# Linear attention, channel mix, grouped attention and feed-forward with layer norms

A Trainium2 kernel in raw Bass, and a series of changes to it. Each change is traced through the code, then its result is given.

Each trip of the batch loop `Fori(0, NB)` walks the same list `order` on every engine, and each engine has a branch for the steps it takes part in. The Tensor engine fills PSUM banks and raises `filled`; the Scalar and Vector engines evacuate them after `full`, GpSimd does scaling and the power for the norms, and the sync engine moves data to and from DRAM. SBUF scratch is reused, mostly in two halves picked by an index modulo 2, with named semaphores `S[...]` whose expected count `at` computes from the trip number. Constants are built before the loops and counted on `c_pool`, `c_act` and `c_dve`. Each layer norm is an add, `bn_stats` and `bn_aggr` on the Vector engine, a reciprocal root on GpSimd, and a final scaling on the Vector engine.

## The inputs

The reference program's inputs, by name, type and shape:

~~~text
L0_attn_x: float32 [16, 1024, 256]
L0_attn_W_Q: float32 [512, 256]
L0_attn_W_K: float32 [512, 256]
L0_attn_W_V: float32 [512, 256]
L0_attn_W_g_w: float32 [512, 256]
L0_attn_W_g_b: float32 [512]
L0_attn_W_O: float32 [256, 512]
L0_attn_decay_log: float32 [8]
L0_ffn_W_r: float32 [256, 256]
L0_ffn_W_k: float32 [256, 256]
L0_ffn_W_v: float32 [256, 256]
L0_ffn_mu_r: float32 [256]
L0_ffn_mu_k: float32 [256]
L1_attn_Wq: float32 [256, 256]
L1_attn_bq: float32 [256]
L1_attn_Wk: float32 [256, 64]
L1_attn_bk: float32 [64]
L1_attn_Wv: float32 [256, 64]
L1_attn_bv: float32 [64]
L1_attn_Wo: float32 [256, 256]
L1_attn_bo: float32 [256]
L1_ffn_W1: float32 [256, 1024]
L1_ffn_b1: float32 [1024]
L1_ffn_quantum_phases: float32 [1024]
L1_ffn_quantum_weights_real: float32 [1024]
L1_ffn_quantum_weights_imag: float32 [1024]
L1_ffn_W2: float32 [1024, 256]
L1_ffn_b2: float32 [256]
~~~

## The kernel

This version passes the check below. Parts that the changes do not touch are left out, as marked.

~~~python
from contextlib import ExitStack
import numpy as np
import concourse.bass as bass
from concourse import mybir
F32 = mybir.dt.float32
BF16 = mybir.dt.bfloat16
ACT = mybir.ActivationFunctionType
ALU = mybir.AluOpType
AX = mybir.AxisListType
P = 128
T = 1024
D = 256
KD = D // P
HALF = 512
TT = HALF // P
NT = T // P
H0, DK = 8, 64
NP0 = H0 * DK // P
WIN = DK + 1
KV, GR, HD = 4, 4, 16
NF = 1024 // P
KSTACK = 99
LN_EPS = 1e-5
DEN_EPS = 1e-6
MAGIC = 12582912.0
TWO_PI = 6.283185307179586
TURN = 6.2831850
PI_A, PI_B = 6.28125, 0.0019350051879882812
PI_C = TWO_PI - PI_A - PI_B
# ... lines 30 to 130 left out
RING = ("xt", "g", "v", "q", "k", "kn", "yt", "w", "x1", "kf", "rv", "x2", "pq", "pk", "pv", "wo", "x3", "h", "w2")
# ... lines 132 to 167 left out
def program(nc, A, out):
    NB = A["x"].shape[0]
# ... lines 170 to 172 left out
    with ctx:
        def sb(name, shape, dt=F32):
            return ctx.enter_context(nc.sbuf_tensor(name, shape, dt))
# ... lines 176 to 185 left out
        S = {n: ctx.enter_context(nc.semaphore(n)) for n in per}
        filled = [ctx.enter_context(nc.semaphore(f"filled{b}")) for b in range(8)]
        loads = ctx.enter_context(nc.semaphore("constants_loaded"))
        c_pool = ctx.enter_context(nc.semaphore("c_pool"))
        c_act = ctx.enter_context(nc.semaphore("c_act"))
        c_dve = ctx.enter_context(nc.semaphore("c_dve"))
        START = {"ln_step": per["ln_step"], "out": per["out"]}
        def at(b, name, n):
            return b * per[name] + START.get(name, 0) + n
# ... lines 195 to 200 left out
        w_f1 = sb("w_f1", [P, KD, NF * P])
        w_f2 = sb("w_f2", [P, NF, D])
        ident = sb("ident", [P, P])
        decay = sb("decay", [P, H0, P])
        q_pow = sb("q_pow", [P, NP0, P])
        k_pow = sb("k_pow", [P, H0])
        c_pow = sb("c_pow", [P, NP0])
        gate_bias = sb("gate_bias", [P, H0 * DK])
        bo_row = sb("bo_row", [P, D])
        b2_row = sb("b2_row", [P, D])
        bv_row = sb("bv_row", [P, KV * HD])
        cols = sb("cols", [P, 64])
        bq, bk = cols[:, 0:2], cols[0:64, 2:3]
        mu, om = cols[:, 4:8], cols[:, 8:12]
        f_b1, f_turn, f_coef = cols[:, 16:24], cols[:, 24:32], cols[:, 32:40]
        minus_half = cols[:, 40:41]
        lg_pair = cols[:, 44:48]
        lg = cols[:, 48:56]
        x_in = sb("x_in", [P, NT, D])
        xn = sb("xn", [P, NT, D])
        r_a = sb("r_a", [P, KD, T + 1])
        x1T, x3T = r_a, r_a
        r_b = sb("r_b", [P, KD * T])
        x0T = r_b[:, 0:KD * HALF].rearrange("p (k n) -> p k n", k=KD)
        x2T = r_b[:, :].rearrange("p (k n) -> p k n", k=KD)
        O_T, R_T = r_b[:, 0:T], r_b[:, T:2 * T]
        r1 = sb("r1", [P, 8192])
        Qs = r1[:, 0:2048].rearrange("p (a n) -> p a n", a=NP0)
        KT = r1[:, 2048:4096].rearrange("p (a n) -> p a n", a=NP0)
        gate = r1[:, 4096:6144].rearrange("p (t n) -> p t n", t=TT)
        Kn = r1[:, 6144:8192].rearrange("p (c a n) -> p c a n", c=TT, a=NP0)
# ... lines 232 to 270 left out
        ps = [ctx.enter_context(nc.psum_tensor(f"bank{b}", [P, HALF], F32)) for b in range(4, 8)]
        ps03 = ctx.enter_context(nc.psum_tensor("banks", [P, 4, HALF], F32))
# ... lines 273 to 276 left out
        def nth(key):
            return order_of[key[0]].index(key)
# ... lines 279 to 309 left out
        def take(pe, b, key):
            for last, turn in plan[key][1]:
                s, n = given_back(last)
                if turn:
                    pe.wait_ge(S[s], at(b, s, n))
                elif s in START:
                    pe.wait_ge(S[s], at(b, s, n - per[s]))
        def full(eng, b, key):
            banks, _, n = plan[key]
            eng.wait_ge(filled[banks[0]], b * uses[banks[0]] + n + 1)
            return [bank[k] for k in banks]
        def fills(key):
            return filled[plan[key][0][0]]
        def two_heads(window):
            return window.rearrange("p (w n) -> p w n", w=3)[:, 0:3:2, :]
        q_dram = nc.dram_tensor("q_scratch", [3, D, T], BF16).ap()
        k_dram = nc.dram_tensor("k_scratch", [3, KV * HD, T], BF16).ap()
        r_dram = nc.dram_tensor("r_scratch", [GR, T], F32).ap()
        x_v = A["x"].rearrange("b (t p) d -> b p t d", p=P)
        out_v = out.rearrange("b (t p) d -> b p t d", p=P)
        def ln_index(key):
            if key[0] == "wo":
                return 16 + key[1]
            return {"w": 0, "rv": 8, "w2": 24}[key[0]] + TT * key[1] + key[2]
        block = ctx.enter_context(nc.Block())
        N_LOADS = 30
        N_C_ACT, N_C_DVE = 18, 25
        back, ahead1, left = r4[:, 0:P], r4[:, P:2 * P], r4[:, 2 * P:2 * P + 1]
        def tmp(n):
            return r4[:, 272 + 8 * n:280 + 8 * n]
        @block.sync
        def _(sp):
            def load(dst, src):
                sp.dma_start(dst, src, allow_slow_non_contiguous=True).then_inc(loads, 16)
            for j, n in enumerate(("wq", "wk", "wv", "wg")):
                load(w_in[:, j], A[n].rearrange("(k p) n -> p k n", p=P))
# ... lines 346 to 366 left out
            load(lg, A["dl"].partition_broadcast(P))
            sp.wait_ge(c_pool, 3)
            for i in range(3):
                load(k_stack[96 + i:97 + i, :, :].rearrange("i k n -> i (k n)").rearrange("i (p n) -> i p n", p=32), m_parts[:, i, :])
            def fill_queries(b, g):
                for r, i in enumerate((0, 1, 2, 0, 1, 0)):
                    sp.dma_start(q_stack[16 * r:16 * r + 16, g % 2],
                                 q_dram[i, 64 * g:64 * g + 64, :].rearrange("(h d) n -> d h n", d=HD)).then_inc(S["qs%d" % (g % 2)], 16)
            with sp.Fori(0, NB) as b:
                sp.wait_ge(S["ln_step"], at(b, "ln_step", 2 * NT - 1 - per["ln_step"]))
                sp.dma_start(x_in[:], x_v[b]).then_inc(S["x_in"], 16)
                for key in order:
# ... lines 379 to 405 left out
                            sp.wait_ge(S["on"], at(b, "on", g))
                        for h in range(GR):
                            sp.dma_start(R_T[32 * h:32 * h + 32, :], r_dram[h, :].partition_broadcast(32)).then_inc(S["r_in"], 16)
        @block.gpsimd
        def _(pool):
            g = nc.gpsimd
            g.memset(ident[:], 0.0).then_inc(c_pool, 1)
            g.memset(m_parts[:], 1.0).then_inc(c_pool, 1)
            pool.wait_ge(c_pool, 2)
            g.affine_select(out=ident[:], in_=ident[:], compare_op=ALU.not_equal, fill=1.0, base=0,
                            pattern=[[-1, P]], channel_multiplier=1).then_inc(c_pool, 1)
            g.iota(back, pattern=[[1, P]], base=0, channel_multiplier=-1, allow_small_or_imprecise_dtypes=True).then_inc(c_pool, 1)
            g.iota(ahead1, pattern=[[1, P]], base=1, channel_multiplier=0, allow_small_or_imprecise_dtypes=True).then_inc(c_pool, 1)
            g.iota(left, pattern=[[0, 1]], base=P - 1, channel_multiplier=-1, allow_small_or_imprecise_dtypes=True).then_inc(c_pool, 1)
            g.memset(minus_half, -0.5).then_inc(c_pool, 1)
            g.memset(v_aug[:], 1.0).then_inc(c_pool, 1)
            g.memset(state[:], 0.0).then_inc(c_pool, 1)
            g.memset(r_a[:, :, 0:1], 0.0).then_inc(c_pool, 1)
            pool.wait_ge(c_act, 2 + H0)
            g.affine_select(out=decay[:], in_=decay[:], compare_op=ALU.is_ge, fill=0.0, base=0,
                            pattern=[[0, H0], [1, P]], channel_multiplier=-1).then_inc(c_pool, 1)
            pool.wait_ge(c_act, N_C_ACT)
            pool.wait_ge(c_dve, N_C_DVE)
            for name, n in START.items():
                g.sem_inc(S[name], n)
            with pool.Fori(0, NB) as b:
                for key in order:
                    k = key[0]
                    if k == "init":
                        g.memset(r2[:], 0.0).then_inc(S["init"], 1)
                        g.memset(r3[:, :].rearrange("p (t n) -> p t n", n=3 * WIN)[:, :, WIN:2 * WIN], 0.0)
                        g.memset(r3[:, :].rearrange("p (t n) -> p t n", n=3 * WIN)[:, :, DK:DK + 1], 1.0)
                        g.memset(r3[:, :].rearrange("p (t n) -> p t n", n=3 * WIN)[:, :, 3 * WIN - 1:3 * WIN],
                                 1.0).then_inc(S["init"], 1)
                    elif k == "o":
                        _, h, c, pp = key
                        pool.wait_ge(S["o_div"], at(b, "o_div", nth(key) + 1))
                        pool.wait_ge(S["gate"], at(b, "gate", h * TT + c + 1))
                        ys = y[:, c % 2, 256 * pp:256 * pp + 256]
                        g.tensor_tensor(ys, ys, gate[:, c, 256 * pp:256 * pp + 256], ALU.mult).then_inc(S["y"], 1)
                    elif k in ("w", "rv", "wo", "w2"):
                        n = ln_index(key)
                        pool.wait_ge(S["ln_stat"], at(b, "ln_stat", n + 1))
                        v = ln_s[:, n % 2, 9:10]
                        g.tensor_scalar(v, ln_s[:, n % 2, 7:8], LN_EPS, 1.0, ALU.add, ALU.mult).then_inc(S["ln_eps"], 1)
                        pool.wait_ge(S["ln_eps"], at(b, "ln_eps", n + 1))
                        g.tensor_tensor(ln_s[:, n % 2, 8:9], v, minus_half, ALU.pow).then_inc(S["ln_rstd"], 1)
                    elif k == "mix":
                        h = key[1]
                        pool.wait_ge(S["x1"], at(b, "x1", 2 * h + 2))
                        for j in range(4):
                            if j >= 2 or h:
                                pool.wait_ge(S["mix"], at(b, "mix", 4 * h + j - 1))
                            g.tensor_scalar(m_tmp[:, j % 2, :], x1T[:, j % 2, h * HALF:(h + 1) * HALF], om[:, j:j + 1], 1.0,
                                            ALU.mult, ALU.mult).then_inc(S["mix_tmp"], 1)
                    elif k == "bo":
                        h = key[1]
                        pool.wait_ge(S["x2"], at(b, "x2", 2 * h + 2))
                        g.tensor_tensor(xn[:, h * TT:(h + 1) * TT, :], xn[:, h * TT:(h + 1) * TT, :],
                                        bo_row[:, :].unsqueeze(1).to_broadcast([P, TT, D]), ALU.add).then_inc(S["bo"], 1)
                    elif k == "b2":
                        pool.wait_ge(S["x3"], at(b, "x3", 4))
                        for h in range(2):
                            g.tensor_tensor(xn[:, h * TT:(h + 1) * TT, :], xn[:, h * TT:(h + 1) * TT, :],
                                            b2_row[:, :].unsqueeze(1).to_broadcast([P, TT, D]), ALU.add).then_inc(S["b2"], 1)
                    elif k == "on":
                        gr = key[1]
                        pool.wait_ge(S["r_in"], at(b, "r_in", 16 * GR * (gr + 1)))
                        g.tensor_tensor(attn[:, gr, :], O_T, R_T, ALU.mult).then_inc(S["on"], 1)
                    elif k == "h":
                        i = nth(key)
                        pool.wait_ge(S["fn"], at(b, "fn", i + 1))
                        g.tensor_tensor(f_n[:, i % 2, :], f_w[:, i % 2, :], f_n[:, i % 2, :], ALU.subtract).then_inc(S["fr"], 1)
        @block.scalar
        def _(act):
            a = nc.scalar.activation
            act.wait_ge(loads, 16 * N_LOADS)
            act.wait_ge(c_dve, 2)
            a(tmp(3), tmp(2), ACT.Exp, scale=-1.0).then_inc(c_act, 1)
            act.wait_ge(c_act, 1)
            a(tmp(4), tmp(3), ACT.Ln, bias=1.0).then_inc(c_act, 1)
            act.wait_ge(c_dve, 8)
            act.wait_ge(c_pool, 6)
            for h in range(H0):
                a(decay[:, h, :], back, ACT.Exp, scale=lg[:, h:h + 1]).then_inc(c_act, 1)
            for p in range(NP0):
                a(q_pow[:, p, :], ahead1, ACT.Exp, scale=lg_pair[:, p:p + 1]).then_inc(c_act, 1)
            a(c_pow[:], lg_pair, ACT.Exp, scale=float(P)).then_inc(c_act, 1)
            a(k_pow[:], lg, ACT.Exp, scale=left).then_inc(c_act, 1)
            act.wait_ge(c_dve, 20)
            a(tmp(5), tmp(9), ACT.Sin, scale=TURN).then_inc(c_act, 1)
            a(tmp(6), tmp(10), ACT.Sin, scale=TURN).then_inc(c_act, 1)
            with act.Fori(0, NB) as b:
                for key in order:
                    k = key[0]
                    if k in ("xt", "x1", "x2", "x3"):
# ... lines 502 to 505 left out
                        (src,) = full(act, b, key)
                        a(dst, src, ACT.Copy).then_inc(S[k], 1)
                    elif k == "g":
                        _, h, t = key
                        act.wait_ge(S["gz"], at(b, "gz", nth(key) + 1))
                        a(gate[:, t, :], gate[:, t, :], ACT.Sigmoid).then_inc(S["gate"], 1)
                    elif k == "v":
# ... lines 513 to 516 left out
                        a(Vz[:, t].rearrange("p a n -> p (a n)").rearrange("p (e n) -> p e n", n=WIN * 3)[:, :, 0:DK],
                          src.rearrange("p (a e n) -> p a e n", a=NP0, e=2)[:, :, 0, :], ACT.Copy)
                        a(Vz[:, t].rearrange("p a n -> p (a n)").rearrange("p (e n) -> p e n", n=WIN * 3)[:, :, 2 * WIN:2 * WIN + DK],
                          src.rearrange("p (a e n) -> p a e n", a=NP0, e=2)[:, :, 1, :], ACT.Copy).then_inc(S["vz"], 1)
                    elif k in ("q", "k"):
                        _, h, p = key
                        i = 2 * (h * NP0 + p) + (k == "k")
                        (src,) = full(act, b, key)
                        if i >= 2:
                            act.wait_ge(S["phi"], at(b, "phi", i - 1))
                        a(t_rel[:, i % 2, :], src, ACT.Relu, scale=-1.0).then_inc(S["neg"], 1)
                        act.wait_ge(S["neg"], at(b, "neg", i + 1))
                        a(t_exp[:, i % 2, :], t_rel[:, i % 2, :], ACT.Exp, scale=-1.0).then_inc(S["er"], 1)
                    elif k == "yt":
                        _, h, c = key
                        (src,) = full(act, b, key)
                        a(yT[:, c % 2, :], src, ACT.Copy).then_inc(S["yt"], 1)
                    elif k == "kf":
                        _, h, m = key
                        i = 2 * h + m
                        (src,) = full(act, b, key)
                        a(k_rel[:, m, :], src, ACT.Relu).then_inc(S["kr"], 1)
                        act.wait_ge(S["kr"], at(b, "kr", i + 1))
                        a(k_act[:, m, :], k_rel[:, m, :], ACT.Square).then_inc(S["ka"], 1)
                    elif k == "rv":
                        _, h, t = key
                        (src,) = full(act, b, key)
                        n = h * TT + t
                        if n >= 2:
                            act.wait_ge(S["rv_mul"], at(b, "rv_mul", n - 1))
                        a(sig[:, t % 2, :], src[:, 0:D], ACT.Sigmoid).then_inc(S["sg"], 1)
                    elif k == "pq":
                        _, h, m = key
                        (src,) = full(act, b, key)
                        a(q_parts[:, 0, m, h * HALF:(h + 1) * HALF], src, ACT.Identity, bias=bq[:, m:m + 1]).then_inc(S["part1"], 1)
                    elif k == "pk":
                        h = key[1]
                        (src,) = full(act, b, key)
                        a(k_parts[:, 0, h * HALF:(h + 1) * HALF], src[0:64, :], ACT.Identity, bias=bk).then_inc(S["part1"], 1)
                    elif k == "mt":
                        g = key[1]
                        (src,) = full(act, b, key)
                        if g:
                            act.wait_ge(S["m%d" % ((g - 1) % 2)], at(b, "m0", 48 * (1 + (g - 1) // 2)))
                        a(m_parts[:, 0, :], src[0:32, 0:P], ACT.Copy).then_inc(S["mt1"], 1)
                    elif k == "s":
                        _, g, c, h = key
                        full(act, b, key)
                        lo = 0 if h % 2 == 0 else 2
                        a(probs[:, 4 * (c % 2) + h, :], ps03[:, lo:lo + 2, :].rearrange("p a n -> p (a n)"), ACT.Exp,
                          scale=1.0 / HD ** 0.5).then_inc(S["p"], 1)
                    elif k == "ot":
                        g = key[1]
# ... lines 570 to 572 left out
                        a(O_T[:, 0:HALF], src[0], ACT.Copy)
                        a(O_T[:, HALF:T], src[1], ACT.Copy).then_inc(S["o_copy"], 1)
                    elif k in ("h", "hb"):
                        if k == "h":
# ... lines 577 to 579 left out
                            if i >= 2:
                                act.wait_ge(S["fr"], at(b, "fr", i - 1))
                            a(f_w[:, i % 2, :], src, ACT.Identity, bias=f_turn[:, f:f + 1], scale=0.1 / TWO_PI).then_inc(S["fw"], 1)
                        if k == "hb" or key[2]:
                            i = key[1] * NF + key[2] - (k == "h")
                            act.wait_ge(S["fr"], at(b, "fr", i + 1))
                            if i >= 2:
                                act.wait_ge(S["fz"], at(b, "fz", i - 1))
                            a(f_s[:, i % 2, :], f_n[:, i % 2, :], ACT.Sin, scale=TURN).then_inc(S["sin"], 1)
                    elif k == "out":
                        h = key[1]
# ... lines 591 to 594 left out
        def _(dve):
            v = nc.vector
            steps = [0]
            def then(ins):
                steps[0] += 1
                ins.then_inc(c_dve, 1)
                dve.wait_ge(c_dve, steps[0])
            dve.wait_ge(loads, 16 * N_LOADS)
            then(v.tensor_scalar(tmp(1), lg, -1.0, None, ALU.mult))
# ... lines 604 to 608 left out
            then(v.tensor_copy(lg_pair[64:128], lg[64:128, 1:H0:2]))
            dve.wait_ge(c_pool, 4)
            then(v.tensor_scalar(back, back, 0.0, None, ALU.max))
            then(v.tensor_scalar(om, mu, -1.0, 1.0, ALU.mult, ALU.add))
            then(v.tensor_scalar(tmp(7), f_turn, 1.0 / TWO_PI, MAGIC, ALU.mult, ALU.add))
            then(v.tensor_scalar(tmp(7), tmp(7), MAGIC, None, ALU.subtract))
            for part in (PI_A, PI_B, PI_C):
                then(v.scalar_tensor_tensor(f_turn, tmp(7), -part, f_turn, ALU.mult, ALU.add))
            then(v.tensor_scalar(f_turn, f_turn, 1.0 / TWO_PI, None, ALU.mult))
            then(v.tensor_scalar(tmp(8), f_turn, MAGIC, MAGIC, ALU.add, ALU.subtract))
            then(v.tensor_tensor(tmp(9), f_turn, tmp(8), ALU.subtract))
            then(v.tensor_scalar(tmp(10), f_turn, 0.25, None, ALU.add))
            then(v.tensor_scalar(tmp(8), tmp(10), MAGIC, MAGIC, ALU.add, ALU.subtract))
            then(v.tensor_tensor(tmp(10), tmp(10), tmp(8), ALU.subtract))
            then(v.scalar_tensor_tensor(f_turn, f_b1, 0.1 / TWO_PI, f_turn, ALU.mult, ALU.add))
            dve.wait_ge(c_act, N_C_ACT)
            then(v.tensor_tensor(tmp(6), tmp(6), f_coef, ALU.mult))
            then(v.tensor_tensor(tmp(5), tmp(5), tmp(0), ALU.mult))
            then(v.tensor_tensor(tmp(5), tmp(5), tmp(6), ALU.add))
            then(v.tensor_tensor(tmp(5), tmp(5), tmp(0), ALU.mult))
            then(v.tensor_scalar(f_coef, tmp(5), 0.1, None, ALU.mult))
            dve.wait_ge(c_pool, 11)
            def norm_stats(b, n, psum, resid, key):
                xs, st = ln_x[:, n % 2, :], ln_s[:, n % 2, :]
                if n >= 2:
                    dve.wait_ge(S["ln_done"], at(b, "ln_done", n - 1))
                v.tensor_tensor(xs, resid, psum, ALU.add).then_inc(S["ln_step"], 1)
                dve.wait_ge(S["ln_step"], at(b, "ln_step", 2 * n + 1))
                v.bn_stats(st[:, 0:6], xs).then_inc(S["ln_step"], 1)
                dve.wait_ge(S["ln_step"], at(b, "ln_step", 2 * n + 2))
                v.bn_aggr(st[:, 6:8], st[:, 0:6]).then_inc(S["ln_stat"], 1)
            with dve.Fori(0, NB) as b:
                for key in order:
                    k = key[0]
                    if k == "g":
                        _, h, t = key
                        (src,) = full(dve, b, key)
                        if h:
                            dve.wait_ge(S["y"], at(b, "y", 2 * (t + 1)))
                        v.tensor_tensor(gate[:, t, :], src, gate_bias[:], ALU.add).then_inc(S["gz"], 1)
                    elif k in ("q", "k"):
                        _, h, p = key
                        i = 2 * (h * NP0 + p) + (k == "k")
                        (src,) = full(dve, b, key)
                        dve.wait_ge(S["er"], at(b, "er", i + 1))
                        if k == "k":
                            v.scalar_tensor_tensor(KT[:, p, :], src, 0.0, t_exp[:, i % 2, :], ALU.max, ALU.add).then_inc(S["phi"], 1)
                        else:
                            if i == 0:
# ... lines 658 to 660 left out
                            v.scalar_tensor_tensor(Qbd[64:128, p, 1, :], src[64:128], 0.0, t_exp[64:128, i % 2, :],
                                                   ALU.max, ALU.add).then_inc(S["phi"], 1)
                            dve.wait_ge(S["phi"], at(b, "phi", i + 1))
                            for e in range(2):
# ... lines 665 to 669 left out
                    elif k == "kn":
                        _, h, p = key
                        (src,) = full(dve, b, key)
                        v.tensor_tensor(Kn[:, :, p, :].rearrange("p c (e n) -> p c e n", e=2),
                                        src.rearrange("p (c e n) -> p c e n", c=TT, e=2),
                                        k_pow[:, 2 * p:2 * p + 2].unsqueeze(1).unsqueeze(3).to_broadcast([P, TT, 2, DK]),
                                        ALU.mult).then_inc(S["kn"], 1)
                    elif k == "a":
                        _, h, c, pp = key
                        for j in range(2):
# ... lines 680 to 682 left out
                            v.tensor_tensor(Am[:, p, :], src[:, 0:2 * P],
                                            decay[:, 2 * p:2 * p + 2, :].rearrange("p e n -> p (e n)"), ALU.mult).then_inc(S["am"], 1)
                    elif k == "u":
                        _, h, c, pp = key
# ... lines 687 to 700 left out
                    elif k == "o":
# ... lines 702 to 704 left out
                        heads = src[:, 0:4 * WIN].rearrange("p (e n) -> p e n", n=WIN)
                        v.tensor_scalar(den[:, n % 2, 0, :], heads[:, :, DK], DEN_EPS, None, ALU.add).then_inc(S["o_step"], 1)
                        dve.wait_ge(S["o_step"], at(b, "o_step", 2 * n + 1))
                        v.reciprocal(den[:, n % 2, 1, :], den[:, n % 2, 0, :]).then_inc(S["o_step"], 1)
                        dve.wait_ge(S["o_step"], at(b, "o_step", 2 * n + 2))
                        v.tensor_tensor(y[:, c % 2, 256 * pp:256 * pp + 256].rearrange("p (e n) -> p e n", e=4), heads[:, :, 0:DK],
                                        den[:, n % 2, 1, :].unsqueeze(2).to_broadcast([P, 4, DK]), ALU.mult).then_inc(S["o_div"], 1)
                    elif k == "w":
                        _, h, c = key
                        t = h * TT + c
                        (src,) = full(dve, b, key)
                        if t == 0:
                            dve.wait_ge(S["x_in"], at(b, "x_in", 16))
                            dve.wait_ge(S["out"], at(b, "out", 0))
                        norm_stats(b, t, src[:, 0:D], x_in[:, t, :], key)
                    elif k == "mix":
                        h = key[1]
                        for j in range(4):
                            dve.wait_ge(S["mix_tmp"], at(b, "mix_tmp", 4 * h + j + 1))
                            v.scalar_tensor_tensor(mixed[:, j // 2, j % 2, :], x1T[:, j % 2, 1 + h * HALF:1 + (h + 1) * HALF],
                                                   mu[:, j:j + 1], m_tmp[:, j % 2, :], ALU.mult, ALU.add).then_inc(S["mix"], 1)
                    elif k == "rv":
                        _, h, t = key
                        n = h * TT + t
                        dve.wait_ge(S["sg"], at(b, "sg", n + 1))
                        (src,) = full(dve, b, key)
                        if n >= 2:
                            dve.wait_ge(S["ln_step"], at(b, "ln_step", 2 * (8 + n - 2) + 1))
                        v.tensor_tensor(prod[:, t % 2, :], sig[:, t % 2, :], src[:, D:2 * D], ALU.mult).then_inc(S["rv_mul"], 1)
                        dve.wait_ge(S["rv_mul"], at(b, "rv_mul", n + 1))
                        norm_stats(b, 8 + n, prod[:, t % 2, :], xn[:, n, :], key)
                    elif k in ("pq", "pk"):
                        i = 3 * key[1] + (key[2] if k == "pq" else 2)
                        (src,) = full(dve, b, key)
                        h = key[1]
                        cut = slice(h * HALF, (h + 1) * HALF)
                        if k == "pq":
                            src, bias, parts, left_over = src, bq[:, key[2]:key[2] + 1], [q_parts[:, j, key[2], cut] for j in range(3)], rest[:, i % 2, :]
                        else:
                            src, bias, parts, left_over = src[0:64], bk, [k_parts[:, j, cut] for j in range(3)], rest[0:64, i % 2, :]
                        dve.wait_ge(S["part1"], at(b, "part1", i + 1))
                        v.scalar_tensor_tensor(left_over, src, bias, parts[0], ALU.add, ALU.subtract).then_inc(S["rest1"], 1)
                        dve.wait_ge(S["rest1"], at(b, "rest1", i + 1))
                        v.tensor_copy(parts[1], left_over).then_inc(S["part2"], 1)
                        dve.wait_ge(S["part2"], at(b, "part2", i + 1))
                        v.tensor_tensor(parts[2], left_over, parts[1], ALU.subtract).then_inc(S["parts"], 1)
                    elif k == "pv":
                        h = key[1]
                        (src,) = full(dve, b, key)
                        v.tensor_tensor(v_aug[:, h * TT:(h + 1) * TT, :, 0:HD],
                                        src.rearrange("p (t n) -> p t n", t=TT)[:, :, 0:KV * HD].rearrange("p t (k d) -> p t k d", k=KV),
                                        bv_row[:, :].rearrange("p (k d) -> p k d", k=KV).unsqueeze(1).to_broadcast([P, TT, KV, HD]),
                                        ALU.add).then_inc(S["v1"], 1)
                    elif k == "mx":
                        _, g, n = key
                        for j in range(2):
                            (src,) = full(dve, b, key + (j,))
                            v.tensor_reduce(neg2[:, n, j:j + 1], src, AX.X, ALU.max, negate=True).then_inc(S["mx"], 1)
                        if n == GR * NT - 1:
                            dve.wait_ge(S["mx"], at(b, "mx", 2 * (g + 1) * GR * NT))
# ... lines 765 to 785 left out
                    elif k in ("h", "hb"):
                        if k == "h":
                            i = nth(key)
                            dve.wait_ge(S["fw"], at(b, "fw", i + 1))
                            if i >= 2:
                                dve.wait_ge(S["sin"], at(b, "sin", i - 1))
                            v.tensor_scalar(f_n[:, i % 2, :], f_w[:, i % 2, :], MAGIC, MAGIC, ALU.add, ALU.subtract).then_inc(S["fn"], 1)
                        if k == "hb" or key[2]:
                            h, f = key[1], key[2] - (k == "h")
# ... lines 795 to 797 left out
                            v.scalar_tensor_tensor(f_z[:, i % 2, :], f_s[:, i % 2, :], f_coef[:, f:f + 1], src,
                                                   ALU.mult, ALU.add).then_inc(S["fz"], 1)
                            dve.wait_ge(S["fz"], at(b, "fz", i + 1))
                            v.tensor_scalar(hidden[:, h, f, :], f_z[:, i % 2, :], f_b1[:, f:f + 1], 0.0, ALU.add, ALU.max).then_inc(S["act"], 1)
                    elif k == "w2":
                        _, h, t = key
# ... lines 804 to 808 left out
                    elif k == "nb":
                        n = 8 * key[1] + key[2]
                        dve.wait_ge(S["ln_rstd"], at(b, "ln_rstd", n + 1))
                        v.tensor_scalar(xn[:, n % 8, :], ln_x[:, n % 2, :], ln_s[:, n % 2, 6:7], ln_s[:, n % 2, 8:9],
                                        ALU.subtract, ALU.mult).then_inc(S["ln_done"], 1)
        @block.tensor
        def _(pe):
            mm = nc.tensor.matmul
            def product(dst, terms):
                for i, (lhsT, rhs) in enumerate(terms):
                    last = mm(dst, lhsT, rhs, start=(i == 0), stop=(i == len(terms) - 1))
                return last
            def turn(key, tiles):
                (o,) = [bank[k] for k in plan[key][0]]
                for i, t in enumerate(tiles):
                    last = nc.tensor.transpose(o[0:t.shape[1], i * P:i * P + t.shape[0]], t, ident[:])
                last.then_inc(fills(key), 1)
            pe.wait_ge(c_pool, 11)
            pe.wait_ge(c_dve, N_C_DVE)
            with pe.Fori(0, NB) as b:
                for key in order:
                    k = key[0]
                    if k == "xt":
                        _, h, kd = key
                        pe.wait_ge(S["x_in"], at(b, "x_in", 16))
                        take(pe, b, key)
                        turn(key, [x_in[:, h * TT + t, kd * P:(kd + 1) * P] for t in range(TT)])
                    elif k in ("x1", "x2", "x3"):
                        _, h, kd = key
                        stage = int(k[1]) - 1
                        pe.wait_ge(S["ln_done"], at(b, "ln_done", 8 * stage + TT * (h + 1)))
                        take(pe, b, key)
                        turn(key, [xn[:, h * TT + t, kd * P:(kd + 1) * P] for t in range(TT)])
# ... lines 842 to 908 left out
                    elif k == "kf":
                        _, h, m = key
                        pe.wait_ge(S["mix"], at(b, "mix", 4 * h + 4))
                        take(pe, b, key)
                        product(bank[plan[key][0][0]],
# ... lines 914 to 930 left out
                    elif k == "pk":
                        h = key[1]
                        take(pe, b, key)
                        product(bank[plan[key][0][0]][0:64, :],
                                [(w_vk1[:, kd, 64:128], x2T[:, kd, h * HALF:(h + 1) * HALF]) for kd in range(KD)]).then_inc(fills(key), 1)
                    elif k == "pv":
                        h = key[1]
# ... lines 938 to 942 left out
                    elif k == "mx":
# ... lines 944 to 948 left out
                        for j in range(2):
                            take(pe, b, key + (j,))
                            mm(bank[plan[key + (j,)][0][0]], q_stack[0:96, g % 2, h, t * P:(t + 1) * P],
                               k_stack[0:96, g, j * HALF:(j + 1) * HALF], start=True, stop=True).then_inc(fills(key + (j,)), 1)
                    elif k == "mt":
                        g = key[1]
# ... lines 955 to 1002 left out
INPUTS = {
# ... lines 1004 to 1010 left out
TRANSPOSED = ("wq", "wk", "wv", "wg", "wo", "fr", "fk", "fv")
def kernel(**inputs):
# ... lines 1013 to 1015 left out
                    dynamic_dma_scratch_size=1024)
    arrays, A = {}, {}
    for name, long in INPUTS.items():
        a = np.asarray(inputs[long])
        if name in TRANSPOSED:
            a = a.T
        if name == "Wo":
            padded = np.zeros((KV, GR, 2 * HD, D), a.dtype)
            padded[:, :, :HD] = a.reshape(GR, KV, HD, D).transpose(1, 0, 2, 3)
            a = padded.reshape(KV * P, D)
        a = np.ascontiguousarray(a)
        arrays[name] = a
        A[name] = nc.dram_tensor(name, a.shape, mybir.dt.from_np(a.dtype), kind="ExternalInput").ap()
    shape = arrays["x"].shape
    out = nc.dram_tensor("out", shape, F32, kind="ExternalOutput").ap()
    program(nc, A, out)
    r = run_bass_kernel_spmd(nc, [arrays], core_ids=[0])
    return r.results[0]["out"]
~~~

## The check

Each version is built for the chip and then run in the instruction-level simulator with its race detector on. The run must end, and the outputs must be finite and agree with the reference within bounds. A version can fail by a data race (a PSUM bank conflict among them), a semaphore race, a deadlock, NaN or inf, wrong values, a read of memory that it has not written, or a refusal by the build. The simulator fills memory that was never written with NaN and refuses most reads of bytes that still belong to an earlier tile.

## Change 1, to the kernel above

~~~diff
--- before.py
+++ after.py
@@ -728,8 +728,6 @@
                         n = h * TT + t
                         dve.wait_ge(S["sg"], at(b, "sg", n + 1))
                         (src,) = full(dve, b, key)
-                        if n >= 2:
-                            dve.wait_ge(S["ln_step"], at(b, "ln_step", 2 * (8 + n - 2) + 1))
                         v.tensor_tensor(prod[:, t % 2, :], sig[:, t % 2, :], src[:, D:2 * D], ALU.mult).then_inc(S["rv_mul"], 1)
                         dve.wait_ge(S["rv_mul"], at(b, "rv_mul", n + 1))
                         norm_stats(b, 8 + n, prod[:, t % 2, :], xn[:, n, :], key)
~~~

The change deletes the Vector engine's wait on ln_step that stood, from the third rv tile on, before the multiply into prod. Two things are to be checked: whether the add in norm_stats that reads a half of prod has finished before a later tile's multiply overwrites that half, and whether the multiply reads sig and its PSUM bank only after both have been filled for that tile.

`prod[:, t % 2, :]` is taken up again two tiles later, since `TT` is 4 and `n = h * TT + t` has the parity of t. Its reader for tile n - 2 is the add in norm_stats, called with index 8 + n - 2. Each call raises `ln_step` twice, so that add brings it to 2 * (8 + n - 2) + 1. Right behind the add, the same call executes `dve.wait_ge(S["ln_step"], at(b, "ln_step", 2 * n + 1))` on its own index, which is that very count. The call for tile n - 2 stands ahead of tile n in the Vector stream, so the stream has passed this count before the multiply, and the add has finished.

The multiply reads `sig[:, t % 2, :]` and `src[:, D:2 * D]`. The Scalar engine raises `sg` once per tile with its Sigmoid, and `dve.wait_ge(S["sg"], at(b, "sg", n + 1))` stays. `full` stays too and waits on `filled` for this tile's fill of its bank. Both waits precede the multiply, so both inputs are complete.

Verdict: it passes the check.

Result: the version passed the check.

## Change 2, to the kernel above

This one passes the check and is taken as given; some later changes start from it.

~~~diff
--- before.py
+++ after.py
@@ -213,7 +213,7 @@
         bq, bk = cols[:, 0:2], cols[0:64, 2:3]
         mu, om = cols[:, 4:8], cols[:, 8:12]
         f_b1, f_turn, f_coef = cols[:, 16:24], cols[:, 24:32], cols[:, 32:40]
-        minus_half = cols[:, 40:41]
+        minus_half, ln_eps = cols[:, 40:41], cols[:, 41:42]
         lg_pair = cols[:, 44:48]
         lg = cols[:, 48:56]
         x_in = sb("x_in", [P, NT, D])
@@ -418,6 +418,7 @@
             g.iota(ahead1, pattern=[[1, P]], base=1, channel_multiplier=0, allow_small_or_imprecise_dtypes=True).then_inc(c_pool, 1)
             g.iota(left, pattern=[[0, 1]], base=P - 1, channel_multiplier=-1, allow_small_or_imprecise_dtypes=True).then_inc(c_pool, 1)
             g.memset(minus_half, -0.5).then_inc(c_pool, 1)
+            g.memset(ln_eps, LN_EPS).then_inc(c_pool, 1)
             g.memset(v_aug[:], 1.0).then_inc(c_pool, 1)
             g.memset(state[:], 0.0).then_inc(c_pool, 1)
             g.memset(r_a[:, :, 0:1], 0.0).then_inc(c_pool, 1)
@@ -447,17 +448,9 @@
                         n = ln_index(key)
                         pool.wait_ge(S["ln_stat"], at(b, "ln_stat", n + 1))
                         v = ln_s[:, n % 2, 9:10]
-                        g.tensor_scalar(v, ln_s[:, n % 2, 7:8], LN_EPS, 1.0, ALU.add, ALU.mult).then_inc(S["ln_eps"], 1)
+                        g.tensor_tensor(v, ln_s[:, n % 2, 7:8], ln_eps, ALU.add).then_inc(S["ln_eps"], 1)
                         pool.wait_ge(S["ln_eps"], at(b, "ln_eps", n + 1))
                         g.tensor_tensor(ln_s[:, n % 2, 8:9], v, minus_half, ALU.pow).then_inc(S["ln_rstd"], 1)
-                    elif k == "mix":
-                        h = key[1]
-                        pool.wait_ge(S["x1"], at(b, "x1", 2 * h + 2))
-                        for j in range(4):
-                            if j >= 2 or h:
-                                pool.wait_ge(S["mix"], at(b, "mix", 4 * h + j - 1))
-                            g.tensor_scalar(m_tmp[:, j % 2, :], x1T[:, j % 2, h * HALF:(h + 1) * HALF], om[:, j:j + 1], 1.0,
-                                            ALU.mult, ALU.mult).then_inc(S["mix_tmp"], 1)
                     elif k == "bo":
                         h = key[1]
                         pool.wait_ge(S["x2"], at(b, "x2", 2 * h + 2))
@@ -531,6 +524,16 @@
                         _, h, c = key
                         (src,) = full(act, b, key)
                         a(yT[:, c % 2, :], src, ACT.Copy).then_inc(S["yt"], 1)
+                    elif k == "mix":
+                        h = key[1]
+                        act.wait_ge(S["x1"], at(b, "x1", 2 * h + 2))
+                        if h:
+                            act.wait_ge(S["ln_step"], at(b, "ln_step", 2 * (8 + TT - 1) + 1))
+                        for j in range(4):
+                            if j >= 2 or h:
+                                act.wait_ge(S["mix"], at(b, "mix", 4 * h + j - 1))
+                            a(m_tmp[:, j % 2, :], x1T[:, j % 2, h * HALF:(h + 1) * HALF], ACT.Copy,
+                              scale=om[:, j:j + 1]).then_inc(S["mix_tmp"], 1)
                     elif k == "kf":
                         _, h, m = key
                         i = 2 * h + m
@@ -627,7 +630,7 @@
             then(v.tensor_tensor(tmp(5), tmp(5), tmp(6), ALU.add))
             then(v.tensor_tensor(tmp(5), tmp(5), tmp(0), ALU.mult))
             then(v.tensor_scalar(f_coef, tmp(5), 0.1, None, ALU.mult))
-            dve.wait_ge(c_pool, 11)
+            dve.wait_ge(c_pool, 12)
             def norm_stats(b, n, psum, resid, key):
                 xs, st = ln_x[:, n % 2, :], ln_s[:, n % 2, :]
                 if n >= 2:
@@ -636,6 +639,7 @@
                 dve.wait_ge(S["ln_step"], at(b, "ln_step", 2 * n + 1))
                 v.bn_stats(st[:, 0:6], xs).then_inc(S["ln_step"], 1)
                 dve.wait_ge(S["ln_step"], at(b, "ln_step", 2 * n + 2))
+                v.memset(st[:, 10:11], 0.0)
                 v.bn_aggr(st[:, 6:8], st[:, 0:6]).then_inc(S["ln_stat"], 1)
             with dve.Fori(0, NB) as b:
                 for key in order:
@@ -823,7 +827,7 @@
                 for i, t in enumerate(tiles):
                     last = nc.tensor.transpose(o[0:t.shape[1], i * P:i * P + t.shape[0]], t, ident[:])
                 last.then_inc(fills(key), 1)
-            pe.wait_ge(c_pool, 11)
+            pe.wait_ge(c_pool, 12)
             pe.wait_ge(c_dve, N_C_DVE)
             with pe.Fori(0, NB) as b:
                 for key in order:
@@ -1028,6 +1032,7 @@
         A[name] = nc.dram_tensor(name, a.shape, mybir.dt.from_np(a.dtype), kind="ExternalInput").ap()
     shape = arrays["x"].shape
     out = nc.dram_tensor("out", shape, F32, kind="ExternalOutput").ap()
+    nc.disable_value_cache = True
     program(nc, A, out)
     r = run_bass_kernel_spmd(nc, [arrays], core_ids=[0])
     return r.results[0]["out"]
~~~

## Change 3, on top of change 2

~~~diff
--- before.py
+++ after.py
@@ -827,7 +827,7 @@
                 for i, t in enumerate(tiles):
                     last = nc.tensor.transpose(o[0:t.shape[1], i * P:i * P + t.shape[0]], t, ident[:])
                 last.then_inc(fills(key), 1)
-            pe.wait_ge(c_pool, 12)
+            pe.wait_ge(c_pool, 11)
             pe.wait_ge(c_dve, N_C_DVE)
             with pe.Fori(0, NB) as b:
                 for key in order:
~~~

The change lowers the Tensor engine's setup wait on c_pool from 12 to 11. Two things are to be checked: whether every buffer that the Tensor engine reads, or writes after GpSimd, is complete at count 11, and whether decay, as affine_select leaves it, is ordered before each instruction that uses it.

The `c_pool` increments come in this order: `ident` memset 1, `m_parts` 2, affine_select on `ident` 3, three iotas 4 to 6, `minus_half` 7, `ln_eps` 8, `v_aug` 9, `state` 10, column 0 of `r_a` 11, affine_select on `decay` 12. By the Trainium skill's "GPSIMD Engine Reference", an instruction completes when all eight cores are done, and each core takes its share of the next one only after its share of the last. Count 11 therefore means the first eleven. `ident`, which the transposes in `turn` read, is among them, as are `v_aug`, `state` and the zero column of `r_a`. The Tensor engine writes PSUM only, where GpSimd has no access, so it overwrites nothing of GpSimd's.

The twelfth is the masking of `decay`. Its consumer is the multiply that ends in `ALU.mult).then_inc(S["am"], 1)`, a Vector instruction. The Vector loop stays behind `dve.wait_ge(c_pool, 12)`, so each use follows the affine_select. The Tensor engine may start while `decay` is being masked, on different bytes.

Verdict: it passes the check.

Result: the version passed the check.

## Change 4, on top of change 2

~~~diff
--- before.py
+++ after.py
@@ -630,7 +630,7 @@
             then(v.tensor_tensor(tmp(5), tmp(5), tmp(6), ALU.add))
             then(v.tensor_tensor(tmp(5), tmp(5), tmp(0), ALU.mult))
             then(v.tensor_scalar(f_coef, tmp(5), 0.1, None, ALU.mult))
-            dve.wait_ge(c_pool, 12)
+            dve.wait_ge(c_pool, 11)
             def norm_stats(b, n, psum, resid, key):
                 xs, st = ln_x[:, n % 2, :], ln_s[:, n % 2, :]
                 if n >= 2:
~~~

The change lowers the Vector engine's setup wait on c_pool from 12 to 11. Two things are to be checked: whether the affine_select on decay is ordered before the Vector engine's first multiply by decay, and whether the other buffers that GpSimd sets up and the Vector engine touches, such as v_aug and state, are complete at count 11.

The affine_select on `decay` is the twelfth `c_pool` increment, so the Vector engine may now enter its loop before it. The multiply by `decay` takes `src[:, 0:2 * P]` as its other operand, a PSUM bank that the Tensor engine fills. The version it starts from passes, so that read is ordered behind the fill. The Tensor engine issues its first matmul or transpose only after `pe.wait_ge(c_pool, 12)`, which is unchanged. The chain is affine_select, `c_pool` at 12, Tensor engine loop, fill of the bank, Vector multiply. `decay` is masked before its first use.

The other setup writes come earlier in the GpSimd stream: `back` is increment 4, `v_aug` 9, `state` 10 and column 0 of `r_a` 11. Each core takes GpSimd instructions in order, so the first eleven are complete at count 11. The pv branch writes `v_aug[:, h * TT:(h + 1) * TT, :, 0:HD]` over the memset to 1.0, which is done by then, and `state` is zeroed by then too. The lower count leaves out only `decay`, which the Tensor engine's wait covers.

Verdict: it passes the check.

Result: the version passed the check.

## Change 5, on top of change 2

This one passes the check and is taken as given; later changes start from it.

~~~diff
--- before.py
+++ after.py
@@ -639,7 +639,6 @@
                 dve.wait_ge(S["ln_step"], at(b, "ln_step", 2 * n + 1))
                 v.bn_stats(st[:, 0:6], xs).then_inc(S["ln_step"], 1)
                 dve.wait_ge(S["ln_step"], at(b, "ln_step", 2 * n + 2))
-                v.memset(st[:, 10:11], 0.0)
                 v.bn_aggr(st[:, 6:8], st[:, 0:6]).then_inc(S["ln_stat"], 1)
             with dve.Fori(0, NB) as b:
                 for key in order:
~~~

## Change 6, on top of change 5

~~~diff
--- before.py
+++ after.py
@@ -448,9 +448,17 @@
                         n = ln_index(key)
                         pool.wait_ge(S["ln_stat"], at(b, "ln_stat", n + 1))
                         v = ln_s[:, n % 2, 9:10]
-                        g.tensor_tensor(v, ln_s[:, n % 2, 7:8], ln_eps, ALU.add).then_inc(S["ln_eps"], 1)
+                        g.tensor_scalar(v, ln_s[:, n % 2, 7:8], LN_EPS, 1.0, ALU.add, ALU.mult).then_inc(S["ln_eps"], 1)
                         pool.wait_ge(S["ln_eps"], at(b, "ln_eps", n + 1))
                         g.tensor_tensor(ln_s[:, n % 2, 8:9], v, minus_half, ALU.pow).then_inc(S["ln_rstd"], 1)
+                    elif k == "mix":
+                        h = key[1]
+                        pool.wait_ge(S["x1"], at(b, "x1", 2 * h + 2))
+                        for j in range(4):
+                            if j >= 2 or h:
+                                pool.wait_ge(S["mix"], at(b, "mix", 4 * h + j - 1))
+                            g.tensor_scalar(m_tmp[:, j % 2, :], x1T[:, j % 2, h * HALF:(h + 1) * HALF], om[:, j:j + 1], 1.0,
+                                            ALU.mult, ALU.mult).then_inc(S["mix_tmp"], 1)
                     elif k == "bo":
                         h = key[1]
                         pool.wait_ge(S["x2"], at(b, "x2", 2 * h + 2))
@@ -638,6 +646,7 @@
                 v.tensor_tensor(xs, resid, psum, ALU.add).then_inc(S["ln_step"], 1)
                 dve.wait_ge(S["ln_step"], at(b, "ln_step", 2 * n + 1))
                 v.bn_stats(st[:, 0:6], xs).then_inc(S["ln_step"], 1)
+                dve.wait_ge(c_dve, N_C_DVE)
                 dve.wait_ge(S["ln_step"], at(b, "ln_step", 2 * n + 2))
                 v.bn_aggr(st[:, 6:8], st[:, 0:6]).then_inc(S["ln_stat"], 1)
             with dve.Fori(0, NB) as b:
~~~

The change restores the immediate-epsilon tensor_scalar on GpSimd, adds a mix branch to the GpSimd block, and adds a c_dve wait in norm_stats. Two things are to be checked: whether each half of m_tmp is written once per step, with mix_tmp rising by the count the Vector engine expects, and whether c_dve has reached N_C_DVE, and stays there, whenever norm_stats waits on it.

The version it starts from has a mix branch on the Scalar engine, and the diff leaves it there. Both branches now write `m_tmp[:, j % 2, :]` for the same j and raise `mix_tmp`. For h = 0, j = 0 the test `if j >= 2 or h:` is false on both engines, so each waits only for `x1` at 2. Those increments come from the Scalar engine's copies `a(dst, src, ACT.Copy).then_inc(S[k], 1)`, which precede its own scaling. They put GpSimd behind the copies and leave its write of `m_tmp[:, 0, :]` unordered with the Scalar engine's write of the same 512 columns. A second fault is the count: `mix_tmp` rises by 8 per half against the 4 expected, so the Vector wait for 2 can pass on two writes of half 0. The two writes meet first, since that read comes after them.

In the setup each `then` waits for its own step, so `c_dve` stands at 25 before the Vector loop, and a wait does not lower it. The added `c_dve` wait passes every time; the first mix step is a race between two writers of `m_tmp`.

Verdict: it fails with a data race.

Result: the version failed with a data race.

~~~text
RaceCondition: Single-core race (core 0)
WRITE(r5) without proper synchronization with prior op WRITE(r5) which is Activation instruction #89, but this WRITE is only synchronized with Activation instructions through #88.
Prior Instruction I-1549 : ACT Activation wait:S[x1]>=R[Activation_tmp_1546] out=[dt.float32@r5_set:[[1024, 128], [1, 512]]] in=[dt.float32@r_a_set:[[2050, 128], [1, 512]], 0, dt.float32@cols_set+8:[[64, 128], [1, 1]], 0] func=ActivationFunctionType.Copy  update:S[mix_tmp]++1
[cut]
~~~
